# A change to a kernel

A Trainium2 kernel in raw Bass. Each change is traced through the code before it is run; then its result is given, and at the end why.

## The inputs

From the reference program:

~~~python
kernel_name = 'mk_gnn_ffn_d2_gnn_r32_1cc710'
~~~

The reference program's inputs, by name, type and shape:

~~~text
x: float32 [3125, 256]
src: int32 [50000]
dst: int32 [50000]
edge_weight: float32 [50000]
L0_gnn_weight: float32 [256, 256]
L0_gnn_bias: float32 [256]
L0_ffn_W_gat: float32 [256, 16]
L0_ffn_att_src: float32 [4, 4]
L0_ffn_att_dst: float32 [4, 4]
L0_ffn_b_gat: float32 [16]
L0_ffn_ln_gamma: float32 [16]
L0_ffn_ln_beta: float32 [16]
L0_ffn_W1: float32 [4, 256, 512]
L0_ffn_b1: float32 [4, 512]
L0_ffn_W2: float32 [4, 512, 256]
L0_ffn_b2: float32 [4, 256]
L0_ffn_edge_index: int32 [2, 32768]
L1_gnn_W1: float32 [256, 256]
L1_gnn_as1: float32 [4, 64]
L1_gnn_ad1: float32 [4, 64]
L1_gnn_b1: float32 [256]
L1_gnn_W2: float32 [256, 256]
L1_gnn_as2: float32 [4, 64]
L1_gnn_ad2: float32 [4, 64]
L1_gnn_b2: float32 [256]
L1_gnn_WN: float32 [256, 256]
L1_gnn_asN: float32 [4, 64]
L1_gnn_adN: float32 [4, 64]
L1_gnn_bN: float32 [256]
L1_ffn_Wr: float32 [256, 8]
L1_ffn_br: float32 [8]
L1_ffn_W1: float32 [8, 256, 512]
L1_ffn_b1: float32 [8, 512]
L1_ffn_W2: float32 [8, 512, 256]
L1_ffn_b2: float32 [8, 256]
L1_ffn_gamma: float32 [256]
L1_ffn_beta: float32 [256]
~~~

## The kernel

This version passes the check below. Parts that the changes do not touch are left out, as marked.

~~~python
from contextlib import ExitStack
import concourse.bass as bass
from concourse import mybir
P = 128
N = 3125
D = 256
E = 50000
EG = 32768
NT = (N + P - 1) // P
LAST = N - (NT - 1) * P
F = 512
WORK = 17476
# ... lines 13 to 15 left out
GN = 5
HEADS = 4
QD = 4
GROUP = 24
DB = 32
STEP = 2.0 ** 50
NS = 4 * NT
# ... lines 23 to 41 left out
        self.eng, self.sem, self.n, self.base, self.i, self.per = eng, sem, 0, 0, None, 0
# ... lines 43 to 47 left out
    def next(self, ins):
        ins.then_inc(self.sem, 1)
        self.n += 1
        at = self.base + self.n
        self.eng.wait_ge(self.sem, at if self.i is None else self.i * self.per + at)
def setup(nc, block, m, x_in):
    made, zeroed, iotas = m.sem("const_made"), m.sem("x_zeroed"), m.sem("iota_made")
    steps, prefixed = m.sem("setup_steps"), m.sem("setup_prefixed")
    @block.gpsimd
    def _(pool):
        nc.gpsimd.memset(m.ident[:, :], 0.0).then_inc(made, 1)
        nc.gpsimd.memset(m.before[:, :], 1.0).then_inc(made, 1)
        nc.gpsimd.iota(m.iota_i[:, :], pattern=[[1, P]], base=0, channel_multiplier=0).then_inc(iotas, 1)
        nc.gpsimd.iota(m.iota_w[:, :], pattern=[[1, NCF]], base=0, channel_multiplier=0).then_inc(iotas, 1)
        nc.gpsimd.iota(m.pid_i[:, :], pattern=[[1, 2]], base=0, channel_multiplier=1).then_inc(iotas, 1)
        pool.wait_ge(made, 2)
        nc.gpsimd.affine_select(out=m.ident[:, :], in_=m.ident[:, :], compare_op=ALU.not_equal, fill=1.0, base=0,
                                pattern=[[-1, P]], channel_multiplier=1).then_inc(made, 1)
        nc.gpsimd.affine_select(out=m.before[:, :], in_=m.before[:, :], compare_op=ALU.is_gt, fill=0.0, base=0,
                                pattern=[[1, P]], channel_multiplier=-1).then_inc(made, 1)
# ... lines 68 to 88 left out
    def _(sp):
        sp.dma_start(m.x[:, 0:NT - 1, :], x_in[0:(NT - 1) * P, :].rearrange("(t p) d -> p t d", p=P)).then_inc(m.x_loaded, 16)
        sp.wait_ge(zeroed, 1)
        sp.dma_start(m.x[0:LAST, NT - 1, :], x_in[(NT - 1) * P:N, :]).then_inc(m.x_loaded, 16)
# ... lines 93 to 100 left out
    for k, at, n in blocks:
        ins = nc.tensor.transpose(m.psum[1][0:n, k * P:(k + 1) * P], hi[:, at:at + n], m.ident[:, :])
# ... lines 103 to 122 left out
def rank_on_vector(nc, dve, m, chain, fc, groups, keyed, turned, hot, owned, ends, sums, counted, taken, hi, own, nchunk, cend, small, slots):
    blocks = rank_blocks(fc)
    width = len(blocks) * P
    keys = m.rank_keys[:, 0:width]
    ps_before, ps_total, ps_own = m.psum[0][:, 0:NT], m.psum[0][:, 64:64 + NT], m.psum[0][:, 128:128 + NT]
    total, add, total_i = small
# ... lines 129 to 134 left out
    for k, at, n in blocks:
        ins = nc.vector.tensor_copy(keys[0:n, k * P:(k + 1) * P], m.psum[1][0:n, k * P:(k + 1) * P])
    chain.next(ins)
    for slot in slots:
        ins = nc.vector.memset(slot, 0.0)
    mark(0)
    for g in range(groups):
        at = slice(g * NT, (g + 1) * NT)
# ... lines 143 to 164 left out
def place_edges(nc, block, m, name, x_in, key_in, val_in, w_in, rec_dram, record, row, bucket):
# ... lines 166 to 172 left out
    steps, spans, spanned, passed, brought = (m.sem(f"{name}_{s}") for s in ("steps", "spans", "spanned", "passed", "brought"))
    keyed, turned, hot, owned, ends, sums, counted, taken = (
# ... lines 175 to 178 left out
    own, total, nchunk, cend, add = (small[:, k, 0:NT] for k in range(5))
# ... lines 180 to 184 left out
    def _(sp):
        sp.wait_ge(cleared, 1)
        sp.dma_start(key[0:pf, :], key_in[0:pf * fc].rearrange("(p f) -> p f", f=fc)).then_inc(loaded, 16)
        sp.dma_start(key[pf:pf + 1, 0:rest], key_in[pf * fc:edges].rearrange("(p f) -> p f", f=rest)).then_inc(loaded, 16)
        sp.wait_ge(cleared, 2)
        for to, part in ((val, val_in), (w, w_in)):
            sp.dma_start(to[0:pf, :], part[0:pf * fc].rearrange("(p f) -> p f", f=fc)).then_inc(brought, 16)
            sp.dma_start(to[pf:pf + 1, 0:rest], part[pf * fc:edges].rearrange("(p f) -> p f", f=rest)).then_inc(brought, 16)
        sp.wait_ge(cleared, 3)
        for k in range(COPIES):
            sp.dma_start(rec_dram[k][0:dummy, :].rearrange("(p c) k -> p (c k)", p=P), m.empty).then_inc(rec_filled, 16)
    @block.vector
    def _(dve):
        nc.vector.memset(key, NT * P).then_inc(cleared, 1)
        nc.vector.memset(val, 0)
        nc.vector.memset(w, 0.0).then_inc(cleared, 1)
        nc.vector.memset(m.empty, 0.0).then_inc(cleared, 1)
    setup(nc, block, m, x_in)
    @block.sync
    def _(sp):
        sp.wait_ge(rec_filled, 16 * COPIES)
    @block.tensor
    def _(pe):
        rank_on_tensor(nc, pe, m, fc, 1, keyed, turned, hot, owned, ends, sums, counted, taken, hi, own)
        pe.wait_ge(spans, 1)
        nc.tensor.transpose(ps_span, span[:, 0, :], m.ident[:, :]).then_inc(spanned, 1)
        pe.wait_ge(passed, 1)
        nc.tensor.matmul(ps_bucket, m.ones[0:NT, :], past, start=True, stop=True).then_inc(counted, 1)
    @block.vector
    def _(dve):
        chain = Chain(dve, steps)
# ... lines 216 to 237 left out
def place_fine(nc, block, m, name, key_in, val_in, nch, record, bucket, own_hot, starts, trip_count):
# ... lines 239 to 242 left out
    steps, spans, spanned, hots, summed = (m.sem(f"{name}_{s}") for s in ("steps", "spans", "spanned", "hots", "summed"))
    keyed, turned_in, hot, owned, ends, sums, counted, taken = (
# ... lines 245 to 250 left out
    total, add = (small[:, 3 + k, 0:NT] for k in range(2))
# ... lines 252 to 254 left out
    turned = m.fine_turned[0:NS, :]
# ... lines 256 to 258 left out
    def _(sp):
        sp.wait_ge(cleared, 1)
        for to, part in ((key, key_in), (val, val_in)):
            sp.dma_start(to[0:pf, :], part[0:pf * fc].rearrange("(p f) -> p f", f=fc)).then_inc(loaded, 16)
            if rest:
                sp.dma_start(to[pf:pf + 1, 0:rest], part[pf * fc:edges].rearrange("(p f) -> p f", f=rest)).then_inc(loaded, 16)
    @block.tensor
    def _(pe):
        rank_on_tensor(nc, pe, m, fc, 4, keyed, turned_in, hot, owned, ends, sums, counted, taken, hi, own)
        pe.wait_ge(spans, 1)
        nc.tensor.transpose(ps_span[:, 0, :], span[:, 0, :], m.ident[:, :])
        nc.tensor.transpose(ps_span[:, 1, :], span[:, 1, :], m.ident[:, :]).then_inc(spanned, 1)
        pe.wait_ge(hots, 1)
        nc.tensor.matmul(ps_bucket, m.pid_wide[0:NS, :], own_hot, start=True, stop=True)
        nc.tensor.matmul(ps_start, m.ones[0:NS, :], start_hot, start=True, stop=True).then_inc(summed, 1)
    @block.vector
    def _(dve):
        chain = Chain(dve, steps)
# ... lines 277 to 312 left out
        dve.wait_ge(summed, 1)
# ... lines 314 to 319 left out
def permute_edges(nc, block, m, name, edges, nch, record, lows, rows):
    fc, ncol = columns_for(edges), nch
    built, scaled, moved, steps = (m.sem(f"{name}_{s}") for s in ("built", "scaled", "moved", "steps"))
# ... lines 323 to 327 left out
    def _(dve):
        chain = Chain(dve, steps)
        for f in range(fc):
            s = f % PERM
            if f >= PERM:
                dve.wait_ge(moved, f - PERM + 1)
# ... lines 334 to 340 left out
        dve.wait_ge(moved, fc)
# ... lines 342 to 348 left out
    def _(act):
        for f in range(fc):
            if scaled_by_act(f):
                s = f % PERM
                act.wait_ge(built, f + 1)
                nc.scalar.activation(row_hot[s][:, 0, :], m.perm_raw[s], ACT.Copy, scale=high[:, f:f + 1])
                nc.scalar.activation(row_hot[s][:, 1, :], m.perm_raw[s], ACT.Copy, scale=low[:, f:f + 1]).then_inc(scaled, 1)
    @block.tensor
    def _(pe):
        for f in range(fc):
            s = f % PERM
            if scaled_by_act(f):
                pe.wait_ge(scaled, scaled_until(f))
            else:
                pe.wait_ge(built, f + 1)
            for k in range(2):
                ins = nc.tensor.matmul(ps[k], row_hot[s][:, k, :], col_hot[s], start=f == 0, stop=f == fc - 1)
            ins.then_inc(moved, 1)
# ... lines 367 to 370 left out
    def _(pool):
        for f in range(fc):
            s = f % COPIES
            if f >= COPIES:
                pool.wait_ge(sent[s], 16 * (f // COPIES))
            nc.gpsimd.indirect_dma_start(
                out=rec_dram[s], out_offset=bass.IndirectOffsetOnAxis(ap=row[:, f:f + 1], axis=0),
                in_=record[:, f, :], in_offset=None).then_inc(sent[s], 16)
        for s in range(COPIES):
            pool.wait_ge(sent[s], 16 * (fc // COPIES))
def merge_edges(nc, block, m, name, edges, rec_dram, rec, index, ranked):
    ncol = NCS
    steps, back = m.sem(f"{name}_steps"), m.sem(f"{name}_back")
    parts = m.work[:, 0:COPIES * 3 * ncol].rearrange("p (k c) -> p k c", k=COPIES)
    @block.sync
    def _(sp):
        sp.wait_ge(ranked, 1)
        for k in range(COPIES):
            sp.wait_ge(m.scatter_sent[k], 16 * (columns_for(edges) // COPIES))
            sp.dma_start(parts[:, k, :], rec_dram[k][0:P * ncol, :].rearrange("(p c) k -> p (c k)", p=P)).then_inc(back, 16)
    @block.vector
    def _(dve):
        chain = Chain(dve, steps)
        dve.wait_ge(back, 16 * COPIES)
        nc.vector.tensor_tensor(parts[:, 0, :], parts[:, 0, :], parts[:, 1, :], ALU.add)
        chain.next(nc.vector.tensor_tensor(parts[:, 2, :], parts[:, 2, :], parts[:, 3, :], ALU.add))
        chain.next(nc.vector.tensor_copy(m.small[:, 0:1], m.ones[:, 0:1]))
        chain.next(nc.vector.tensor_tensor(rec, parts[:, 0, :], parts[:, 2, :], ALU.add))
        low = rec.rearrange("p (c k) -> p c k", k=3)[:, :, 0]
        nc.vector.tensor_copy(index, rec.rearrange("p (c k) -> p c k", k=3)[:, :, 1])
        chain.next(nc.vector.tensor_scalar(low, low, -1.0, None, ALU.add))
class Norm:
    def __init__(self, m, name, src, dst):
        self.summed, self.squared, self.filled, self.steps, self.done = (
            m.sem(f"{name}_{s}") for s in ("summed", "squared", "filled", "steps", "done"))
        self.mean, self.var, self.std = (m.stats[:, k, 0:NT] for k in range(3))
        self.m, self.src, self.dst = m, src, dst
    def sums(self, nc, chain, g):
        at = slice(g * GN, (g + 1) * GN)
        chain.next(nc.vector.tensor_reduce(self.mean[:, at], self.src[:, at, :], AX.X, ALU.add))
        nc.vector.tensor_scalar(self.mean[:, at], self.mean[:, at], -1.0 / D, None, ALU.mult).then_inc(self.summed, 1)
    def squares(self, nc, act, g):
        at = slice(g * GN, (g + 1) * GN)
        act.wait_ge(self.summed, g + 1)
        for t in range(g * GN, (g + 1) * GN):
            ins = nc.scalar.activation(self.m.squares[:, t % GN, :], self.src[:, t, :], ACT.Square, bias=self.mean[:, t:t + 1],
                                       accum_out=self.var[:, t:t + 1])
        ins.then_inc(self.filled, 1)
        act.wait_ge(self.filled, g + 1)
        nc.scalar.activation(self.std[:, at], self.var[:, at], ACT.Sqrt, scale=1.0 / D, bias=self.m.eps[:, 0:1]).then_inc(self.squared, 1)
    def scale(self, nc, dve, chain, g):
        at = slice(g * GN, (g + 1) * GN)
        dve.wait_ge(self.squared, g + 1)
        chain.next(nc.vector.reciprocal(self.std[:, at], self.std[:, at]))
        for t in range(g * GN, (g + 1) * GN):
            ins = nc.vector.tensor_scalar(self.dst[:, t, :], self.src[:, t, :], self.mean[:, t:t + 1], self.std[:, t:t + 1], ALU.add, ALU.mult)
        ins.then_inc(self.done, 1)
def norm_rows(nc, block, m, norm, loaded=None):
    groups = NT // GN
    @block.vector
    def _(dve):
        chain = Chain(dve, norm.steps)
        if loaded is not None:
            dve.wait_ge(loaded, 32)
        for g in range(groups):
            norm.sums(nc, chain, g)
        dve.wait_ge(norm.summed, groups)
        for g in range(groups):
            norm.scale(nc, dve, chain, g)
        dve.wait_ge(norm.done, groups)
    @block.scalar
# ... lines 442 to 448 stand in the diff
    hw = HEADS * w1
    rw = hw + HEADS if att else width
    loaded, folded, turned, copied, made, taken, stored, atted, at_taken, steps = (
        m.sem(f"{name}_{s}") for s in ("loaded", "folded", "turned", "copied", "made", "taken", "stored", "atted", "attaken", "steps"))
# ... lines 453 to 458 stand in the diff
        return [(src[DB * j:DB * (j + 1), GN * g:GN * (g + 1), h * dh:(h + 1) * dh],
                 of_group[DB * h:DB * (h + 1), :, :].rearrange("p (t j) w -> p t j w", j=4)[:, :, j, 0:dh]) for h in range(HEADS) for j in range(4)]
    TB = 3
    ps_t = [m.psum[j][:, 0:2 * P].rearrange("p (k n) -> p k n", k=2) for j in range(TB)]
    n_w = width + 2 * HEADS if att else width
# ... lines 464 to 473 left out
    def _(sp):
        sp.dma_start(wt[:, :, 0:width], w_in.rearrange("(k p) n -> p k n", p=P)).then_inc(loaded, 16)
        if att:
            sp.dma_start(m.att[:, 0, 0:width], att_src.rearrange("h c -> (h c)").partition_broadcast(P)).then_inc(loaded, 16)
            sp.dma_start(m.att[:, 1, 0:width], att_dst.rearrange("h c -> (h c)").partition_broadcast(P)).then_inc(loaded, 16)
        if bias_in is not None:
            sp.dma_start(m.bias[:, :], bias_in.partition_broadcast(P)).then_inc(loaded, 16)
        for t in range(NT):
            sp.wait_ge(taken, t + 1)
            sp.dma_start(table[t * P:(t + 1) * P, 0:rw], rows[:, t, 0:rw]).then_inc(stored, 16)
        n_stored = NT
        if att:
            sp.wait_ge(at_taken, (NT + 3) // 4)
            sp.dma_start(at_dram[:, :], m.at_rows[0:2 * HEADS, :]).then_inc(stored, 16)
# ... lines 488 to 490 left out
    def _(act):
        def keep_ends(g):
            last = min(4 * g + 4, NT)
# ... lines 494 to 500 stand in the diff
            if prior == 1:
                nc.scalar.activation(turned_tile(t), ps_t[t % TB], ACT.Relu).then_inc(copied, 1)
            else:
                nc.scalar.copy(turned_tile(t), ps_t[t % TB]).then_inc(copied, 1)
# ... lines 505 to 510 left out
    def _(pe):
        def turn(t):
            if t >= TB:
                pe.wait_ge(copied, t - TB + 1)
            if after is not None:
                pe.wait_ge(after, t // GN + 1)
            for k in range(2):
                ins = nc.tensor.transpose(ps_t[t % TB][:, k, :], src[:, t, k * P:(k + 1) * P], m.ident[:, :])
            ins.then_inc(turned, 1)
        def turn_ends(t):
# ... lines 521 to 523 left out
            nc.tensor.transpose(ps_a[t // 4 % 2][:, t % 4 * P:(t % 4 + 1) * P], rows[:, t, rows_ends], m.ident[:, :]).then_inc(atted, 1)
# ... lines 525 to 530 left out
        for t in range(NT):
            if t + 2 < NT:
                turn(t + 2)
            pe.wait_ge(copied, t + 1)
# ... lines 535 to 545 left out
    if prior is not None:
        @block.gpsimd
        def _(pool):
            for g in range(NT // GN):
                pool.wait_ge(scaled, g + 1)
                for out, part in places(g)[:POOLED]:
                    ins = nc.gpsimd.tensor_copy(out, part)
                ins.then_inc(moved, 1)
    @block.vector
    def _(dve):
        chain = Chain(dve, steps)
        def settle(g):
            of, tiles = slice(4 * GN * g, 4 * GN * (g + 1)), slice(GN * g, GN * (g + 1))
# ... lines 559 to 561 left out
            nc.vector.tensor_tensor(sums[:, of, 0:dh], sums[:, of, 0:dh], den.unsqueeze(2).to_broadcast([P, 4 * GN, dh]), ALU.mult).then_inc(scaled, 1)
            dve.wait_ge(scaled, g + 1)
# ... lines 564 to 566 left out
            dve.wait_ge(moved, g + 1)
            if prior == 0:
                nc.vector.scalar_tensor_tensor(src[:, tiles, :], src[:, tiles, :], 0.0, m.xn[:, tiles, :], ALU.max, ALU.add).then_inc(after, 1)
            else:
                dve.sem_inc(after, 1)
        def fold():
            prod = m.prod[:, :, 0:width]
            dve.wait_ge(loaded, 48 if bias_in is None else 64)
# ... lines 575 to 578 left out
        def take(t):
            dve.wait_ge(made, t + 1)
            if not att:
                nc.vector.tensor_copy(rows[:, t, 0:width], ps_h[t % TB]).then_inc(taken, 1)
                return
            heads = rows[:, t, 0:hw].rearrange("p (h w) -> p h w", h=HEADS)
            made_h = ps_h[t % TB][:, 0:width].rearrange("p (h c) -> p h c", h=HEADS)
            if bias_in is None:
                nc.vector.tensor_copy(heads[:, :, 0:dh], made_h)
            else:
                nc.vector.tensor_tensor(heads[:, :, 0:dh], made_h, m.bias[:, :].rearrange("p (h c) -> p h c", h=HEADS), ALU.add)
            nc.vector.tensor_copy(rows[:, t, rows_ends], ps_h[t % TB][:, width:n_w]).then_inc(taken, 1)
        def ones_for(tiles):
            nc.vector.memset(rows[:, tiles, 0:hw].rearrange("p t (h w) -> p t h w", h=HEADS)[:, :, :, dh], 1.0)
        if prior is None:
# ... lines 594 to 600 stand in the diff
            fold()
            settle(1)
            for g in range(NT // GN):
                ones_for(slice(GN * g, GN * (g + 1)))
# ... lines 605 to 608 left out
def sum_edges(nc, block, m, name, table, rec, index, bucket, bias_in, edges, nch, record, lows, sources):
    hot, summed, taken, biased, built, scaled, moved, steps, loaded = (
        m.sem(f"{name}_{s}") for s in ("hot", "summed", "taken", "biased", "built", "scaled", "moved", "steps", "loaded"))
# ... lines 612 to 624 left out
    def _(sp):
        sp.dma_start(m.bias[:, :], bias_in.partition_broadcast(P)).then_inc(loaded, 16)
    @block.vector
    def _(dve):
        def mark(c):
            if c >= PS:
                dve.wait_ge(summed, c - PS + 1)
            nc.vector.tensor_scalar(f.hot[c % PS][:, :], m.iota[:, :], part[:, c, 0:1], part[:, c, 2:3], ALU.is_equal, ALU.mult).then_inc(hot, 1)
        def take(c, b):
            dve.wait_ge(summed, c + 1)
# ... lines 635 to 637 left out
        def build(g):
            s = g % PERM
            if g >= PERM:
                dve.wait_ge(moved, g - PERM + 1)
            nc.vector.tensor_scalar(col_hot[s], m.iota_wide[:, 0:nch], to_col[:, g:g + 1], None, ALU.is_equal)
            nc.vector.tensor_scalar(m.perm_raw[s], m.iota_wide[:, 0:P], to_row[:, g:g + 1], None, ALU.is_equal).then_inc(built, 1)
        def unpack():
            chain = Chain(dve, steps)
            dve.wait_ge(moved, fc)
# ... lines 647 to 655 left out
        nc.vector.tensor_tensor(m.x[:, :, :], m.x[:, :, :], m.bias[:, :].unsqueeze(1).to_broadcast([P, NT, D]), ALU.add).then_inc(biased, 1)
# ... lines 657 to 670 left out
    def _(pool):
        for c in range(NCS):
            if c >= RS:
                pool.wait_ge(summed, c - RS + 1)
            nc.gpsimd.indirect_dma_start(
                out=f.rows[c % RS][:, :], out_offset=None, in_=table,
                in_offset=bass.IndirectOffsetOnAxis(ap=index[:, c:c + 1], axis=0)).then_inc(landed[c % RS], 16)
    @block.scalar
    def _(act):
        for g in range(fc):
            s = g % PERM
            act.wait_ge(built, g + 1)
            nc.scalar.activation(row_hot[s][:, 0, :], m.perm_raw[s], ACT.Copy, scale=high[:, g:g + 1])
            nc.scalar.activation(row_hot[s][:, 1, :], m.perm_raw[s], ACT.Copy, scale=low[:, g:g + 1]).then_inc(scaled, 1)
    @block.tensor
    def _(pe):
        def move(g):
            pe.wait_ge(scaled, g + 1)
            for k in range(2):
                ins = nc.tensor.matmul(ps_moved[k], row_hot[g % PERM][:, k, :], col_hot[g % PERM], start=g == 0, stop=g == fc - 1)
            ins.then_inc(moved, 1)
        for c in range(NCS):
# ... lines 693 to 696 left out
            nc.tensor.matmul(ps[c % PS], f.hot[c % PS][:, :], f.rows[c % RS][:, :], start=True, stop=True).then_inc(summed, 1)
            for g in range(due(c - behind), due(c - behind + 1)):
                move(g)
def attend_edges(nc, block, m, name, width, table, at_dram, nch, lows, rows_in, bucket, own_hot, starts, trip_count):
    dh = width // HEADS
# ... lines 702 to 705 left out
    s_ = lambda n: m.sem(f"{name}_{n}")
    passed, staged, fenced, masked, turned, reduced, lifted, leaked, top, exped, shrunk, turned2, evacd, summed, taken, steps, acc_in, at_in, tabled, ready = (
# ... lines 708 to 725 left out
    def _(sp):
        sp.dma_start(f.at[0:NS, :, :], at_dram.rearrange("q (s d) -> s q d", d=DB)).then_inc(at_in, 16)
        for h in range(HEADS):
            sp.dma_start(acc[DB * h:DB * (h + 1), :, :], table[:, h * w1:(h + 1) * w1].rearrange("(s d) c -> d s c", d=DB)).then_inc(acc_in, 16)
        sp.wait_ge(acc_in, 16 * HEADS)
    @block.gpsimd
    def _(pool):
# ... lines 733 to 742 left out
        trips = pool.value_load(trip_count, min_val=least, max_val=most)
# ... lines 744 to 749 left out
    def _(dve):
# ... lines 751 to 775 left out
        def body(q, k, turn, last=None):
# ... lines 777 to 799 left out
            nc.vector.scalar_tensor_tensor(neg, neg, 0.2, neg, ALU.mult, ALU.min).then_inc(steps, 1)
            if before:
                add_up(q + (-2), s2, 3, b[3])
            dve.wait_ge(steps, q * 3 + 3)
# ... lines 804 to 814 left out
        trips = dve.value_load(trip_count, min_val=least, max_val=most)
# ... lines 816 to 829 left out
    def _(act):
# ... lines 831 to 852 left out
        def back(q, s):
            act.wait_ge(turned2, q * QD + QD)
            if not isinstance(q, int) or q >= 2:
                act.wait_ge(summed, q + (-1))
# ... lines 857 to 870 left out
        trips = act.value_load(trip_count, min_val=least, max_val=most)
# ... lines 872 to 879 left out
    def _(pe):
        def turn(q, s):
# ... lines 882 to 886 left out
            ins.then_inc(turned, 1)
        def turn_back(q, s):
            if not isinstance(q, int) or q >= 2:
                pe.wait_ge(evacd, q + (-1))
            for t in range(QD):
                pe.wait_ge(exped, q * QD + t + 1)
                nc.tensor.transpose(ps_p[s % 2][:, t * P:(t + 1) * P], f.pt[s % 2][:, t, :], m.ident[:, :]).then_inc(turned2, 1)
        def add_rows(q, s):
# ... lines 895 to 901 left out
            ins.then_inc(summed, 1)
# ... lines 903 to 908 left out
        at = f.at[0:NS, :, :].rearrange("p q d -> p (q d)")
        nc.tensor.matmul(ps_self, at[:, 0:P], own_hot, start=True, stop=True)
        nc.tensor.matmul(ps_dst, at[:, P:2 * P], own_hot, start=True, stop=True).then_inc(tabled, 1)
        trips = pe.value_load(trip_count, min_val=least, max_val=most)
# ... lines 913 to 918 left out
        for k in range(U):
            body(trips * U + (U + k), k, last=k)
def attended(nc, m, chain, width):
    dh = width // HEADS
    acc = m.acc[:, :, :].rearrange("p t d -> p (t d)")[:, 0:NS * (dh + 1)].rearrange("p (s w) -> p s w", s=NS)
    den = m.den[:, :, :].rearrange("p t h -> p (t h)")
    chain.next(nc.vector.tensor_scalar(den, acc[:, :, dh], 1e-16, None, ALU.add))
    chain.next(nc.vector.reciprocal(den, den))
    chain.next(nc.vector.tensor_tensor(acc[:, :, 0:dh], acc[:, :, 0:dh], den.unsqueeze(2).to_broadcast([P, NS, dh]), ALU.mult))
    pairs = [(acc[DB * h:DB * (h + 1), :, :].rearrange("p (t j) w -> p t j w", j=4)[:, :, j, 0:dh], h, j) for h in range(HEADS) for j in range(4)]
# ... lines 929 to 963 stand in the diff
        def turned_out(g):
            for j in range(GN):
                t = g * GN + j
                act.wait_ge(turned, t + 1)
                nc.scalar.copy(m.xt[:, :, t * P:(t + 1) * P], ps_t[j]).then_inc(out, 1)
        copies(0)
        copies(1)
        for g in range(groups):
# ... lines 972 to 993 stand in the diff
        norm_chain = Chain(dve, norm.steps)
        def settle(g):
            of = slice(4 * GN * g, 4 * GN * (g + 1))
            den = m.den[:, :, :].rearrange("p t h -> p (t h)")[:, of]
            chain.next(nc.vector.tensor_scalar(den, sums[:, of, dh], 1e-16, None, ALU.add))
# ... lines 999 to 1016 stand in the diff
        for g in range(groups):
            if g + 1 < groups:
                settle(g + 1)
            join(g)
# ... lines 1021 to 1027 stand in the diff
    W = 16
    at = [11100]
    def take(*shape):
        n = 1
        for d in shape:
            n *= d
        v = m.work[:, at[0]:at[0] + n]
# ... lines 1035 to 1048 left out
    def _(sp):
        for k, a in enumerate((b_in, gamma_in, beta_in)):
            sp.dma_start(m.bias[:, k * W:(k + 1) * W], a.partition_broadcast(P)).then_inc(loaded, 16)
    @block.vector
    def _(dve):
        chain = Chain(dve, steps)
# ... lines 1055 to 1074 left out
        nc.vector.tensor_tensor(sc, sc, wide(top, NE), ALU.subtract).then_inc(to_exp, 1)
        chain.next(nc.vector.tensor_scalar(rank, rank, 2.0, None, ALU.is_lt))
        dve.wait_ge(exped, 1)
        chain.next(nc.vector.tensor_tensor(sc, sc, rank, ALU.mult))
# ... lines 1079 to 1090 stand in the diff
    chain.next(nc.vector.tensor_tensor(gt, at_j, at_i, ALU.is_gt))
    chain.next(nc.vector.tensor_tensor(eq, at_j, at_i, ALU.is_equal))
# ... lines 1093 to 1099 stand in the diff
    loaded, steps, logits_in, e1, e1d, e2, e2d, e3, e3d, index, wide_in = (
        m.sem(f"{name}_{s}") for s in ("loaded", "steps", "logits", "e1", "e1d", "e2", "e2d", "e3", "e3d", "index", "wide"))
    got, first = m.expert_got, m.expert_first
    work = m.work
    mu = work[:, 12256:12258]
    muw = work[:, 12300:12300 + 2 * P].rearrange("p (k n) -> p k n", k=2)
    wr = work[:, 12600:12600 + 2 * NE].rearrange("p (k e) -> p k e", k=2)
    br = work[:, 12620:12620 + NE]
# ... lines 1108 to 1118 left out
    def _(sp):
        sp.dma_start(wr, wr_in.rearrange("(k p) e -> p k e", p=P)).then_inc(loaded, 16)
        sp.dma_start(br, br_in.partition_broadcast(P)).then_inc(loaded, 16)
        sp.wait_ge(index, 1)
        for k in range(2):
            e = sp.value_load(chosen[0:1, k:k + 1], min_val=0, max_val=NE - 1)
            sp.dma_start(m.w1[k][:, :, :], w1_in[bass.ds(e, 1), :, :].rearrange("o (k p) f -> p (o k) f", p=P)).then_inc(first[k], 16)
            with nc.allow_non_contiguous_dma(reason="512 biases to the partitions of their features"):
# ... lines 1127 to 1143 stand in the diff
        chain.next(nc.vector.tensor_tensor(rw, ps_logit, br, ALU.add))
        for n, (ready, done) in enumerate(((e1, e1d), (e2, e2d))):
            chain.next(nc.vector.tensor_reduce(top, rw, AX.X, ALU.max))
            nc.vector.tensor_scalar(rw, rw, top, None, ALU.subtract).then_inc(ready, 1)
            dve.wait_ge(done, 1)
# ... lines 1149 to 1164 left out
        nc.vector.tensor_tensor(diff, val[:, 1:2], val[:, 0:1], ALU.subtract).then_inc(e3, 1)
        dve.wait_ge(e3d, 1)
        chain.next(nc.vector.tensor_scalar(tot, diff, 1.0, None, ALU.add))
        chain.next(nc.vector.reciprocal(tot, tot))
# ... lines 1169 to 1182 stand in the diff
    ps_h = [m.psum_all[:, 2 * b:2 * b + 2, 0:half] for b in range(2)]
    ps_y = [m.psum[4 + j % 4][:, 0:D] for j in range(GN)]
    trips = NT // GN
    assert trips % 2 == 1
    KF = F // P
    ht = [m.work[:, s * KF * GN * P:(s + 1) * KF * GN * P].rearrange("p (k n) -> p k n", k=KF) for s in range(2)]
    @block.sync
    def _(sp):
        if params is not None:
            w1_in, b1_in, w2_in, b2_in = params
            for e in range(ne):
# ... lines 1194 to 1196 left out
                sp.dma_start(m.w1[s][:, :, :], w1_in[e].rearrange("(k p) f -> p k f", p=P)).then_inc(loaded[s], 16)
                sp.dma_start(m.w2[s][:, :, :], w2_in[e].rearrange("(k p) d -> p k d", p=P)).then_inc(loaded[s], 16)
                with nc.allow_non_contiguous_dma(reason="512 biases to the partitions of their features"):
                    sp.dma_start(m.b1[s][:, :], b1_in[e].rearrange("(k p) -> p k", p=P)).then_inc(loaded[s], 16)
                sp.dma_start(m.b2[s][:, :], b2_in[e].partition_broadcast(P)).then_inc(loaded[s], 16)
    @block.tensor
    def _(pe):
        def hide(e, i):
            w1 = m.w1[e % 2]
            for f in range(KF):
                pe.wait_ge(gelud, i * KF + (e * trips * KF + f + 1))
# ... lines 1208 to 1212 left out
        def show(e, i, s):
            w2 = m.w2[e % 2]
            pe.wait_ge(gelud, i * KF + (e * trips * KF + KF + 2))
# ... lines 1216 to 1225 left out
        else:
            pe.wait_ge(turned, NT)
# ... lines 1228 to 1245 left out
    def _(act):
        def gelu(e, i, s):
            for f in range(KF):
                act.wait_ge(hidden, i * KF + (e * trips * KF + f + 1))
                act.wait_ge(made, i * GN + (e * NT + 1))
                nc.scalar.activation(ht[s][:, f, :].rearrange("p (a n) -> p a n", a=2), ps_h[f % 2], ACT.Gelu,
                                     bias=m.b1[e % 2][:, f:f + 1]).then_inc(gelud, 1)
        act.sem_inc(gelud, 2)
        for e in range(ne):
# ... lines 1255 to 1258 left out
            if norm is not None and e == ne - 1:
                for i in range(trips):
                    gelu(e, i, (e + i) % 2)
                    if i >= 2:
                        norm.squares(nc, act, i - 2)
# ... lines 1264 to 1269 stand in the diff
            gelu(e, trips - 1, e % 2)
    @block.vector
    def _(dve):
        def add(e, i):
            for j in range(GN):
                t = i * GN + j
                gate = m.gates[:, e, bass.ds(t, 1)]
# ... lines 1277 to 1306 left out
class Finish:
    def __init__(self, m, norm):
        self.loaded, self.based, self.scaled, self.made, self.stored = (m.sem(f"fin_{s}") for s in ("loaded", "based", "scaled", "made", "stored"))
        self.m, self.norm = m, norm
    def begin(self, nc, dve):
        m = self.m
        dve.wait_ge(self.loaded, 32)
        nc.vector.tensor_tensor(m.x[:, :, :], m.x[:, :, :], m.prod[:, 0, :].unsqueeze(1).to_broadcast([P, NT, D]), ALU.add).then_inc(self.based, 1)
        dve.wait_ge(self.based, 1)
    def group(self, nc, dve, g):
        m = self.m
        at = slice(g * GN, (g + 1) * GN)
        dve.wait_ge(self.norm.done, g + 1)
# ... lines 1320 to 1331 stand in the diff
                first, last = g * GN, min((g + 1) * GN, NT - 1)
                sp.dma_start(y_out[first * P:last * P, :].rearrange("(t p) d -> p t d", p=P), m.xn[:, first:last, :]).then_inc(self.stored, 16)
                n_stored += 16
            sp.dma_start(y_out[(NT - 1) * P:N, :], m.xn[0:LAST, NT - 1, :]).then_inc(self.stored, 16)
            sp.wait_ge(self.stored, n_stored + 16)
class Memory:
    turn = 0
    semaphores = None
def memory(nc, ctx):
    m = Memory()
    def sb(name, shape, dt=F32):
        return ctx.enter_context(nc.sbuf_tensor(name, shape, dt))
    m.dma_sem = lambda name: ctx.enter_context(nc.semaphore(name))
    m.x = sb("x", [P, NT, D])
    m.xn = sb("xn", [P, NT, D])
# ... lines 1347 to 1350 left out
    m.work = sb("work", [P, WORK])
# ... lines 1352 to 1383 left out
    m.squares = m.work[:, 9800:9800 + GN * D].rearrange("p (k d) -> p k d", k=GN)
# ... lines 1385 to 1390 left out
    m.trips = sb("trips", [P, 3], I32)
    m.ident, m.before, m.ones, m.iota = (sb(n, [P, P]) for n in ("ident", "before", "ones", "iota"))
    m.iota_i = m.work[:, 0:P].bitcast(I32)
    m.iota_w = m.work[:, 400:400 + NCF].bitcast(I32)
    m.pid_i = m.work[:, 300:302].bitcast(I32)
    m.iotac, m.pid, m.dummy, m.lower = sb("iotac", [P, NCF]), sb("pid", [P, 2]), sb("dummy_rows", [P, 2]), sb("lower", [P, 8, 8])
    m.stats = sb("stats", [P, 3, NT])
    m.eps = sb("eps", [P, 1])
    m.bias, m.prod, m.att = sb("bias", [P, D]), sb("prod", [P, 2, D]), sb("att", [P, 2, D])
# ... lines 1400 to 1406 stand in the diff
    at = [0]
    def view(*shape):
        n = 1
        for d in shape:
            n *= d
        v = m.work[:, at[0]:at[0] + n]
# ... lines 1413 to 1423 left out
    at[0] = 0
# ... lines 1425 to 1431 left out
    f.at = view(2 * HEADS, DB)
# ... lines 1433 to 1436 left out
    at[0] = 8 * GN * P
# ... lines 1438 to 1442 left out
    m.psum_all = ctx.enter_context(nc.psum_tensor("psum", [P, 8, 512], F32))
# ... lines 1444 to 1446 left out
class Stage:
    def __init__(self, nc, m):
        self.nc, self.m = nc, m
        if m.semaphores is None:
            m.semaphores = max(nc.free_semaphores) + 1 - 2 * SEMAPHORES
    def __enter__(self):
# ... lines 1453 to 1456 left out
        m.sem = lambda name: self.ctx.enter_context(nc.semaphore(name, num=next(numbers)))
        self.block = nc.Block()
        block = self.block.__enter__()
        @block.sync
        def _(sp):
            sp.sem_clear(range(other, other + SEMAPHORES))
# ... lines 1463 to 1467 left out
def program(nc, a, y_out):
    with ExitStack() as ctx:
# ... lines 1470 to 1474 left out
        ends_att = nc.dram_tensor("ends_att", [2 * HEADS, NT * P], F32).ap()
        sorted_dram = [nc.dram_tensor(f"sorted{c}", [P * NCS + P, 3], F32).ap() for c in range(COPIES)]
        xn, hidden = m.xn[:, :, :], m.hidden
# ... lines 1478 to 1488 left out
        with Stage(nc, m) as block:
            scatter_edges(nc, block, m, "scatter", E, sorted_dram, m.record, m.row)
            norm = Norm(m, "norm0", m.x[:, :, :], xn)
# ... lines 1492 to 1495 left out
            ranked = m.sem("ranked")
            @block.vector
            def _(dve):
                dve.sem_inc(ranked, 1)
            permute_edges(nc, block, m, "permute2", E, NCF, m.fine_record[1], m.lows[1][:, :], m.sources[1][:, :])
            merge_edges(nc, block, m, "merge", E, sorted_dram, m.rec[:, :], m.index[:, :], ranked)
        with Stage(nc, m) as block:
            sum_edges(nc, block, m, "sum", table_sum, m.rec[:, :], m.index, m.bucket[0], a["L0_gnn_bias"],
# ... lines 1504 to 1537 stand in the diff
        "L1_gnn_b2", "L1_gnn_WN", "L1_gnn_asN", "L1_gnn_adN", "L1_gnn_bN", "L1_ffn_Wr", "L1_ffn_br", "L1_ffn_W1", "L1_ffn_b1",
        "L1_ffn_W2", "L1_ffn_b2", "L1_ffn_gamma", "L1_ffn_beta"]
def kernel(**inputs):
    import numpy as _np
# ... lines 1542 to 1554 left out
~~~

## The check

Each version is built for the chip and then run in the instruction-level simulator with its race detector on. The run must end, and the outputs must be finite and agree with the reference within bounds. A version can fail by a data race, a semaphore race, a deadlock, NaN or inf, wrong values, a read of memory that it has not written, or a refusal by the build. The simulator fills memory that was never written with NaN and refuses most reads of bytes that still belong to an earlier tile.

## Change 1, to the kernel above

~~~diff
--- before.py
+++ after.py
@@ -442,7 +442,7 @@
     def _(act):
         for g in range(groups):
             norm.squares(nc, act, g)
-def project(nc, block, m, name, w_in, width, src, table, att_src=None, att_dst=None, at_dram=None, keep_t=None, after=None, bias_in=None, prior=None):
+def project(nc, block, m, name, w_in, width, src, table, att_src=None, att_dst=None, at_dram=None, keep_t=None, after=None, bias_in=None, prior=None, norm=None):
     att = att_src is not None
     dh = width // HEADS
     w1 = dh + 1 if att else dh
@@ -453,6 +453,8 @@
     POOLED = 6
     if prior is not None:
         scaled, moved, after = (m.sem(f"{name}_{s}") for s in ("scaled", "moved", "settled"))
+    if norm is not None:
+        after = norm.done
     sums = m.acc[:, :, :].rearrange("p t d -> p (t d)")[:, 0:NS * (dh + 1)].rearrange("p (s w) -> p s w", s=NS)
     def places(g):
         of_group = sums[:, 4 * GN * g:4 * GN * (g + 1), :]
@@ -494,7 +496,12 @@
             act.wait_ge(atted, last)
             n = (last - 4 * g) * P
             nc.scalar.copy(m.at_rows[0:2 * HEADS, g * 4 * P:g * 4 * P + n], ps_a[g % 2][:, 0:n]).then_inc(at_taken, 1)
+        if norm is not None:
+            norm.squares(nc, act, 0)
+            norm.squares(nc, act, 1)
         for t in range(NT):
+            if norm is not None and t % GN == 0 and 0 < t // GN < NT // GN - 1:
+                norm.squares(nc, act, t // GN + 1)
             act.wait_ge(turned, t + 1)
             if t >= XS and keep_t is None:
                 act.wait_ge(made, t - XS + 1)
@@ -594,7 +601,14 @@
             if att:
                 ones_for(slice(0, NT))
                 fold()
+            if norm is not None:
+                norm_chain = Chain(dve, norm.steps)
+                for g in range(NT // GN):
+                    norm.sums(nc, norm_chain, g)
+                norm.scale(nc, dve, norm_chain, 0)
             for t in range(NT):
+                if norm is not None and t % GN == 0 and t // GN + 1 < NT // GN:
+                    norm.scale(nc, dve, norm_chain, t // GN + 1)
                 take(t)
         else:
             settle(0)
@@ -929,35 +943,43 @@
     return pairs
 def at_node(out, h, j, dh):
     return out[DB * j:DB * (j + 1), :, h * dh:(h + 1) * dh]
-def finish_layer(nc, block, m, name, norm):
-    steps, scaled, moved, copied, joined, based, turned, out, summed = (
-        m.sem(f"{name}_{s}") for s in ("steps", "scaled", "moved", "copied", "joined", "based", "turned", "out", "summed"))
+def finish_layer(nc, block, m, name, norm, routing):
+    steps, scaled, moved, copied, placed, joined, based, turned, out, summed = (
+        m.sem(f"{name}_{s}") for s in ("steps", "scaled", "moved", "copied", "placed", "joined", "based", "turned", "out", "summed"))
+    HELD = len(m.finish_rows)
     dh = D // HEADS
     groups = NT // GN
-    POOLED, COPIED = 6, 5
+    POOLED, COPIED = 6, 6
+    routing.needs(out, summed)
     sums = m.acc[:, :, :].rearrange("p t d -> p (t d)")[:, 0:NS * (dh + 1)].rearrange("p (s w) -> p s w", s=NS)
     held = m.finish_rows
     ps_t = [m.psum[j][:, 0:2 * P].rearrange("p (k n) -> p k n", k=2) for j in range(GN)]
-    ps_mean = m.psum_all[:, 6:8, 0]
+    ps_mean = routing.ps_mean
     def places(g):
         of_group = sums[:, 4 * GN * g:4 * GN * (g + 1), :]
-        return [(held[g % 2][DB * j:DB * (j + 1), :, h * dh:(h + 1) * dh],
+        return [(held[g % HELD][DB * j:DB * (j + 1), :, h * dh:(h + 1) * dh],
                  of_group[DB * h:DB * (h + 1), :, :].rearrange("p (t j) w -> p t j w", j=4)[:, :, j, 0:dh]) for h in range(HEADS) for j in range(4)]
     @block.gpsimd
     def _(pool):
         for g in range(groups):
             pool.wait_ge(scaled, g + 1)
-            if g >= 2:
-                pool.wait_ge(based, g - 1)
+            if g:
+                pool.wait_ge(joined, g)
+            if g >= HELD:
+                pool.wait_ge(based, g - HELD + 1)
             for to, part in places(g)[:POOLED]:
                 ins = nc.gpsimd.tensor_copy(to, part)
             ins.then_inc(moved, 1)
+            pool.wait_ge(moved, g + 1)
+            pool.wait_ge(copied, g + 1)
+            pool.wait_ge(placed, g + 1)
+            nc.gpsimd.tensor_tensor(held[g % HELD], held[g % HELD], m.xn[:, GN * g:GN * (g + 1), :], ALU.add).then_inc(joined, 1)
     @block.scalar
     def _(act):
         def copies(g):
             act.wait_ge(scaled, g + 1)
-            if g >= 2:
-                act.wait_ge(based, g - 1)
+            if g >= HELD:
+                act.wait_ge(based, g - HELD + 1)
             for to, part in places(g)[POOLED:POOLED + COPIED]:
                 ins = nc.scalar.copy(to, part)
             ins.then_inc(copied, 1)
@@ -972,22 +994,35 @@
             norm.squares(nc, act, g)
             if g + 2 < groups:
                 copies(g + 2)
-            if g:
+            if 0 < g < groups - 1:
                 turned_out(g - 1)
+        routing.on_scalar(act)
+        turned_out(groups - 2)
         turned_out(groups - 1)
     @block.tensor
     def _(pe):
-        for t in range(NT):
-            n = P if t < NT - 1 else LAST
-            pe.wait_ge(norm.done, t // GN + 1)
-            if t >= GN:
-                pe.wait_ge(out, t - GN + 1)
-            for k in range(2):
-                ins = nc.tensor.transpose(ps_t[t % GN][:, k, :], m.xn[:, t, k * P:(k + 1) * P], m.ident[:, :])
-            ins.then_inc(turned, 1)
-            for k in range(2):
-                ins = nc.tensor.matmul(ps_mean[:, k:k + 1], m.xn[0:n, t, k * P:(k + 1) * P], m.ones[0:n, 0:1], start=t == 0, stop=t == NT - 1)
-        ins.then_inc(summed, 1)
+        def column_sums(g):
+            pe.wait_ge(norm.done, g + 1)
+            for t in range(g * GN, (g + 1) * GN):
+                n = P if t < NT - 1 else LAST
+                for k in range(2):
+                    ins = nc.tensor.matmul(ps_mean[:, k:k + 1], m.xn[0:n, t, k * P:(k + 1) * P], m.ones[0:n, 0:1], start=t == 0, stop=t == NT - 1)
+            return ins
+        def transposes(g):
+            for t in range(g * GN, (g + 1) * GN):
+                if t >= GN:
+                    pe.wait_ge(out, t - GN + 1)
+                for k in range(2):
+                    ins = nc.tensor.transpose(ps_t[t % GN][:, k, :], m.xn[:, t, k * P:(k + 1) * P], m.ident[:, :])
+                ins.then_inc(turned, 1)
+        for g in range(groups - 2):
+            column_sums(g)
+            transposes(g)
+        column_sums(groups - 2)
+        column_sums(groups - 1).then_inc(summed, 1)
+        routing.on_tensor(pe)
+        transposes(groups - 2)
+        transposes(groups - 1)
     @block.vector
     def _(dve):
         chain = Chain(dve, steps)
@@ -999,18 +1034,15 @@
             chain.next(nc.vector.reciprocal(den, den))
             nc.vector.tensor_tensor(sums[:, of, 0:dh], sums[:, of, 0:dh], den.unsqueeze(2).to_broadcast([P, 4 * GN, dh]), ALU.mult).then_inc(scaled, 1)
             dve.wait_ge(scaled, g + 1)
-            if g >= 2:
-                dve.wait_ge(based, g - 1)
+            if g >= HELD:
+                dve.wait_ge(based, g - HELD + 1)
             for to, part in places(g)[POOLED + COPIED:]:
                 ins = nc.vector.tensor_copy(to, part)
-            chain.next(ins)
+            ins.then_inc(placed, 1)
         def join(g):
             tiles = slice(GN * g, GN * (g + 1))
-            dve.wait_ge(moved, g + 1)
-            dve.wait_ge(copied, g + 1)
-            nc.vector.tensor_tensor(held[g % 2], held[g % 2], m.xn[:, tiles, :], ALU.add).then_inc(joined, 1)
             dve.wait_ge(joined, g + 1)
-            nc.vector.scalar_tensor_tensor(m.x[:, tiles, :], held[g % 2], 0.0, m.x[:, tiles, :], ALU.max, ALU.add).then_inc(based, 1)
+            nc.vector.scalar_tensor_tensor(m.x[:, tiles, :], held[g % HELD], 0.0, m.x[:, tiles, :], ALU.max, ALU.add).then_inc(based, 1)
             dve.wait_ge(based, g + 1)
             norm.sums(nc, norm_chain, g)
         settle(0)
@@ -1021,7 +1053,8 @@
             if g:
                 norm.scale(nc, dve, norm_chain, g - 1)
         norm.scale(nc, dve, norm_chain, groups - 1)
-    return out, summed, ps_mean
+        routing.on_vector(dve)
+    return out
 def gate_nodes(nc, block, m, name, b_in, gamma_in, beta_in):
     NE = 4
     loaded, steps, var_ready, std_ready, to_exp, exped = (m.sem(f"{name}_{s}") for s in ("loaded", "steps", "var", "std", "toexp", "exped"))
@@ -1079,12 +1112,12 @@
         chain.next(nc.vector.tensor_reduce(tot, sc, AX.X, ALU.add))
         chain.next(nc.vector.reciprocal(tot, tot))
         chain.next(nc.vector.tensor_tensor(m.gates[:, :, :].rearrange("p e t -> p t e"), sc, wide(tot, NE), ALU.mult))
-    @block.scalar
-    def _(act):
+    def on_scalar(act):
         act.wait_ge(var_ready, 1)
         nc.scalar.activation(std, var, ACT.Sqrt).then_inc(std_ready, 1)
         act.wait_ge(to_exp, 1)
         nc.scalar.activation(sc, sc, ACT.Exp).then_inc(exped, 1)
+    return on_scalar
 def rank_of(nc, m, chain, sc, gt, eq, rank, ne, nt):
     at_j = sc.unsqueeze(2).to_broadcast([P, nt, ne, ne])
     at_i = sc.unsqueeze(3).to_broadcast([P, nt, ne, ne])
@@ -1093,7 +1126,10 @@
     chain.next(nc.vector.tensor_tensor(eq, eq, m.lower[:, 0:ne, 0:ne].unsqueeze(1).to_broadcast([P, nt, ne, ne]), ALU.mult))
     chain.next(nc.vector.tensor_tensor(gt, gt, eq, ALU.add))
     chain.next(nc.vector.tensor_reduce(rank, gt, AX.X, ALU.add))
-def route(nc, block, m, name, wr_in, br_in, w1_in, b1_in, w2_in, b2_in, column_sums, ps_mean):
+class Route:
+    def needs(self, turned, column_sums):
+        self.turned, self.column_sums = turned, column_sums
+def route(nc, block, m, name, wr_in, br_in, w1_in, b1_in, w2_in, b2_in):
     NE = 8
     capacity = float(-(-int(N * 1.25) // NE))
     assert capacity == 489.0
@@ -1127,17 +1163,17 @@
                 sp.dma_start(m.b1[k][:, :], b1_in[bass.ds(e, 1), :].rearrange("o (k p) -> p (o k)", p=P)).then_inc(first[k], 16)
             sp.dma_start(m.w2[k][:, :, :], w2_in[bass.ds(e, 1), :, :].rearrange("o (k p) d -> p (o k) d", p=P)).then_inc(got[k], 16)
             sp.dma_start(m.b2[k][:, :], b2_in[bass.ds(e, 1), :].rearrange("o d -> (o d)").partition_broadcast(P)).then_inc(got[k], 16)
-    @block.tensor
-    def _(pe):
+    routing = Route()
+    routing.ps_mean = ps_mean = m.psum_all[:, 6:8, 0]
+    def on_tensor(pe):
         pe.wait_ge(wide_in, 1)
         pe.wait_ge(loaded, 32)
         for k in range(2):
             ins = nc.tensor.matmul(ps_logit, muw[:, k, :], wr[:, k, :], start=k == 0, stop=k == 1)
         ins.then_inc(logits_in, 1)
-    @block.vector
-    def _(dve):
+    def on_vector(dve):
         chain = Chain(dve, steps)
-        dve.wait_ge(column_sums, 1)
+        dve.wait_ge(routing.column_sums, 1)
         chain.next(nc.vector.tensor_scalar(mu, ps_mean, 1.0 / N, None, ALU.mult))
         nc.vector.tensor_copy(muw, mu.unsqueeze(2).to_broadcast([P, 2, P])).then_inc(wide_in, 1)
         dve.wait_ge(logits_in, 1)
@@ -1169,14 +1205,16 @@
         chain.next(nc.vector.tensor_copy(m.gates[:, 0, :], tot.to_broadcast([P, NT])))
         chain.next(nc.vector.tensor_tensor(tot, tot, diff, ALU.mult))
         chain.next(nc.vector.tensor_copy(m.gates[:, 1, :], tot.to_broadcast([P, NT])))
-    @block.scalar
-    def _(act):
+    def on_scalar(act):
         for ready, done in ((e1, e1d), (e2, e2d)):
             act.wait_ge(ready, 1)
             nc.scalar.activation(ex, rw, ACT.Exp).then_inc(done, 1)
         act.wait_ge(e3, 1)
         nc.scalar.activation(diff, diff, ACT.Exp).then_inc(e3d, 1)
-def experts(nc, block, m, name, ne, out, params=None, turned=None, norm=None, end=None):
+        nc.scalar.activation(m.idle[:, 0:1], m.ones[:, 0:1], ACT.Gelu)
+    routing.on_tensor, routing.on_vector, routing.on_scalar = on_tensor, on_vector, on_scalar
+    return routing
+def experts(nc, block, m, name, ne, out, params=None, turned=None, norm=None, end=None, gates=None):
     loaded = [m.sem(f"{name}_loaded{s}") for s in range(2)]
     hidden, gelud, made, added, biased = (m.sem(f"{name}_{s}") for s in ("hidden", "gelud", "made", "added", "biased"))
     half = GN * P // 2
@@ -1264,6 +1302,12 @@
                 for g in range(trips - 2, trips):
                     norm.squares(nc, act, g)
                 continue
+            if gates is not None and e == 0:
+                for i in range(trips):
+                    gelu(e, i, (e + i) % 2)
+                    if i == 0:
+                        gates(act)
+                continue
             with act.Fori(0, trips // 2) as i:
                 for u in range(2):
                     gelu(e, i * 2 + u, (e + u) % 2)
@@ -1320,12 +1364,16 @@
         nc.vector.tensor_tensor(m.xn[:, at, :], m.xn[:, at, :], m.bias[:, :].unsqueeze(1).to_broadcast([P, GN, D]), ALU.mult).then_inc(self.scaled, 1)
         dve.wait_ge(self.scaled, g + 1)
         nc.vector.tensor_tensor(m.xn[:, at, :], m.xn[:, at, :], m.x[:, at, :], ALU.add).then_inc(self.made, 1)
-    def store(self, block, gamma_in, beta_in, y_out):
+    def load(self, block, gamma_in, beta_in):
         m = self.m
         @block.sync
         def _(sp):
             sp.dma_start(m.bias[:, :], gamma_in.partition_broadcast(P)).then_inc(self.loaded, 16)
             sp.dma_start(m.prod[:, 0, :], beta_in.partition_broadcast(P)).then_inc(self.loaded, 16)
+    def store(self, block, y_out):
+        m = self.m
+        @block.sync
+        def _(sp):
             n_stored = 0
             for g in range(NT // GN):
                 sp.wait_ge(self.made, g + 1)
@@ -1400,7 +1448,7 @@
     m.small, m.idle = sb("small", [P, 16]), sb("idle", [P, 1])
     m.gates = sb("gates", [P, 4, NT])
     m.expert_rows = sb("expert_rows", [P, 14], I32)
-    m.finish_rows = [m.work[:, b:b + GN * D].rearrange("p (t d) -> p t d", t=GN) for b in (12900, 12900 + GN * D)]
+    m.finish_rows = [m.work[:, b:b + GN * D].rearrange("p (t d) -> p t d", t=GN) for b in (0, GN * D, 2 * GN * D)]
     m.slot_xt = [m.work[:, 256 * j:256 * (j + 1)].rearrange("p (k n) -> p k n", k=2) for j in range(4)]
     m.w_mat = m.work[:, 1100:1100 + 2 * (D + 2 * HEADS)].rearrange("p (k n) -> p k n", k=2)
     m.at_rows = m.work[:, 2000:2000 + NT * P]
@@ -1504,34 +1552,31 @@
                       EG, NCFG, m.fine_record[0], m.lows[0][:, :], m.sources[0][:, :])
         with Stage(nc, m) as block:
             norm = Norm(m, "norm1", m.x[:, :, :], xn)
-            norm_rows(nc, block, m, norm)
             project(nc, block, m, "gate", a["L0_ffn_W_gat"], 16, m.xn, table_gate, a["L0_ffn_att_src"], a["L0_ffn_att_dst"], ends_gate, keep_t=m.xt,
-                    after=norm.done)
+                    norm=norm)
         with Stage(nc, m) as block:
             attend_edges(nc, block, m, "gatt", 16, table_gate, ends_gate, NCFG, m.lows[0], m.sources[0], m.bucket[1], m.own_hot[0][0:NS, :],
                          m.starts[0][:, :], m.trips[0:1, 1:2])
         with Stage(nc, m) as block:
-            gate_nodes(nc, block, m, "gates", a["L0_ffn_b_gat"], a["L0_ffn_ln_gamma"], a["L0_ffn_ln_beta"])
-            experts(nc, block, m, "ffn0", 4, m.x, (a["L0_ffn_W1"], a["L0_ffn_b1"], a["L0_ffn_W2"], a["L0_ffn_b2"]))
+            gates = gate_nodes(nc, block, m, "gates", a["L0_ffn_b_gat"], a["L0_ffn_ln_gamma"], a["L0_ffn_ln_beta"])
+            experts(nc, block, m, "ffn0", 4, m.x, (a["L0_ffn_W1"], a["L0_ffn_b1"], a["L0_ffn_W2"], a["L0_ffn_b2"]), gates=gates,
+                    norm=Norm(m, "norm2", m.x[:, :, :], xn))
         layers = (("W1", "as1", "ad1", "b1"), ("W2", "as2", "ad2", "b2"), ("WN", "asN", "adN", "bN"))
         for k, (w, att_src, att_dst, b) in enumerate(layers):
             with Stage(nc, m) as block:
-                if k == 0:
-                    norm = Norm(m, "norm2", m.x[:, :, :], xn)
-                    norm_rows(nc, block, m, norm)
                 project(nc, block, m, f"l{k}p", a["L1_gnn_" + w], D, m.xn if k == 0 else hidden, table_att,
-                        a["L1_gnn_" + att_src], a["L1_gnn_" + att_dst], ends_att, after=None if k else norm.done, bias_in=a["L1_gnn_" + b], prior=k - 1 if k else None)
+                        a["L1_gnn_" + att_src], a["L1_gnn_" + att_dst], ends_att, bias_in=a["L1_gnn_" + b], prior=k - 1 if k else None)
             with Stage(nc, m) as block:
                 attend_edges(nc, block, m, f"l{k}e", D, table_att, ends_att, NCF, m.lows[1], m.sources[1], m.bucket[2], m.own_hot[1][0:NS, :],
                              m.starts[1][:, :], m.trips[0:1, 2:3])
         with Stage(nc, m) as block:
-            turned, column_sums, ps_mean = finish_layer(nc, block, m, "finish", Norm(m, "norm3", m.x[:, :, :], xn))
-            route(nc, block, m, "route", a["L1_ffn_Wr"], a["L1_ffn_br"], a["L1_ffn_W1"], a["L1_ffn_b1"], a["L1_ffn_W2"], a["L1_ffn_b2"],
-                  column_sums, ps_mean)
             norm = Norm(m, "norm4", xn, xn)
             end = Finish(m, norm)
+            end.load(block, a["L1_ffn_gamma"], a["L1_ffn_beta"])
+            routing = route(nc, block, m, "route", a["L1_ffn_Wr"], a["L1_ffn_br"], a["L1_ffn_W1"], a["L1_ffn_b1"], a["L1_ffn_W2"], a["L1_ffn_b2"])
+            turned = finish_layer(nc, block, m, "finish", Norm(m, "norm3", m.x[:, :, :], xn), routing)
             experts(nc, block, m, "ffn1", 2, m.xn, turned=turned, norm=norm, end=end)
-            end.store(block, a["L1_ffn_gamma"], a["L1_ffn_beta"], y_out)
+            end.store(block, y_out)
 _INS = ["x", "src", "dst", "edge_weight", "L0_gnn_weight", "L0_gnn_bias", "L0_ffn_W_gat", "L0_ffn_att_src", "L0_ffn_att_dst",
         "L0_ffn_b_gat", "L0_ffn_ln_gamma", "L0_ffn_ln_beta", "L0_ffn_W1", "L0_ffn_b1", "L0_ffn_W2", "L0_ffn_b2",
         "L0_ffn_edge_index", "L1_gnn_W1", "L1_gnn_as1", "L1_gnn_ad1", "L1_gnn_b1", "L1_gnn_W2", "L1_gnn_as2", "L1_gnn_ad2",
~~~

### Trace

1. Hunks in order.
   - `project` gains `norm`: `after = norm.done`, `squares` goes into the ACT part, and `sums`/`scale` go into the DVE part.
   - `finish_layer`: three held buffers, the add moved to Pool, new semaphore `placed`, `COPIED` 6, PE split into `column_sums` and `transposes`, and route callbacks.
   - `gate_nodes` returns its ACT part as a function; `route` returns its ACT, PE and DVE parts as functions on a `Route`.
   - `experts` gains `gates`, called after the first gelu trip.
   - `Finish.load` is split from `store`.
   - `finish_rows` moves to work 0, 1280 and 2560, ending at 3840.
   - `program`: norm1 goes into `project`, norm2 into the ffn0 experts.

2. `project`, names. `after` is set before `pe.wait_ge(after, t // GN + 1)`. Only the gate call passes `norm`, and there `prior` is None. For k=0, `after` stays None; xn must come from the ffn0 stage, which now owns norm2.

3. `project`, trips by hand (NT=25, five groups). DVE runs all five `sums`, then `scale(0)`, which needs `squared` 1. At t=0 it runs `scale(1)`, which needs `squared` 2. ACT runs `squares(0)` and `squares(1)` before any turned tile, so both arrive.
   - Middle: DVE at t=5 wants `squared` 3. ACT gives it at its own t=5, after copying tiles 0 to 4, which need only `done` 1. PE's `turn(10)` comes at its t=8 and needs `scale(2)`, issued after `take(4)`. No cycle appears.
   - Last: `squares(4)` comes at ACT t=15 and `scale(4)` at DVE t=15. The guard `0 < t // GN < 4` gives groups 2, 3 and 4 exactly once. `scale` reads `mean` on DVE: its wait on `squared` implies ACT waited for `summed`.

4. Does `squares` meet the rows now? `m.squares` is work 9800 to 11080, and `ones_for`/`take` now run while ACT writes it. Formerly `dve.wait_ge(norm.done, groups)` kept them apart. The definition of `rows` is left out; the printed pieces, `w_mat` 1100 to 1628 and `at_rows` 2000 to 5200, lie below. This remains an unplaced risk.

5. `finish_layer`, waits by hand, HELD=3.
   - g=0: DVE scales and increments `placed`; ACT `copies(0)` gives `copied` 1; Pool copies, waits `moved`, `copied` and `placed`, adds, and gives `joined` 1. DVE `settle(1)` precedes `join(0)`, with no wait between that could block.
   - g=2: `copies(2)` follows `squares(0)`, which needs `summed` from `join(0)`. Served.
   - g=3: `copies(3)`, `settle(3)` and Pool wait `based` 1, given by `join(0)`. g=4 waits `based` 2, from `join(1)`; DVE reaches `settle(4)` after `join(2)`.
   - The removed DVE waits on `moved` and `copied` reappear on Pool, and the removed `chain.next(ins)` is replaced by `placed`. Pool's read across partitions copied by other Q7 cores is covered by `pool.wait_ge(moved, g + 1)`, as the Trainium skill's GPSIMD page asks.
   - Pool's add has only SBUF operands, so its lack of PSUM access does not arise.

6. The tail. ACT runs `turned_out(0)`, `(1)` and `(2)` at g=1, 2 and 3; PE's loop covers groups 0 to 2, so these are fed. After `squares(4)`, ACT enters `on_scalar`, waiting `e1`. DVE reaches `on_vector` after `scale(4)` and waits `summed`; PE gives it after `column_sums(4)`, which needs `done` 5. PE then runs logits, then `transposes(3)`: t=15 needs `out` 11, and 15 are there. No cycle.

7. PSUM. Transposes use banks 0 to 4, and `ps_mean` one column each of banks 6 and 7. The mean groups open at t=0 while transposes fill other banks, so no `first_mm` clears their bits. Can logits collide with the late transposes? The bank of `ps_logit` is left out. Before the change its matmul already ran unordered with ACT's last reads of `ps_t`, so a bank there would already have collided.

8. Held buffers against `ht`: 0 to 2560 and 2560 to 5120 overlap them. The first ffn1 gelu waits `hidden`, and `hide` sits behind `pe.wait_ge(turned, NT)`, that is `out` 25, which follows `done` 5 and every `based`. Closed by that chain.

9. xn in ffn1. Formerly `summed` followed all transposes, so DVE's later writes to xn were ordered after them. Now `summed` and `logits_in` precede `transposes(3)` and `(4)`. Does the experts' DVE write xn early? `add` consumes `show` results, made behind `turned` NT, so the accumulation is ordered. A bias write counted by `biased` may precede that; those lines are left out. `routing.turned` is stored and no printed line reads it. This is the sharpest open risk, a data race if such a write reaches the tiles that `transposes(3)` and `(4)` read.

10. `gates` in ffn0. ACT runs `gelu(0,0)` before the Sqrt and Exp that DVE's gating awaits. `gelu(0,0)` needs `hidden` and `made` 1; the initial credit of `made` is unseen, but was already needed before any `show`. DVE then adds after gating. Trips 0 to 4 each run once with slot i%2, as the Fori did. gate work starts at 11100, past `squares`.

11. norm2 in ffn0: src m.x is `out`, dst xn is unused there since tokens come from xt. The DVE part with `end=None` is left out; the signature gives both defaults.

12. `load` moves gamma and beta to the start of the stage. The printed parts of finish and route read neither `m.bias` nor `m.prod`. One extra semaphore, `placed`; the limit is unseen.

13. No printed line fails. The riskiest new access is DVE's write of xn beside PE's late transposes, closed in the printed part by `pe.wait_ge(turned, NT)` ahead of `made`. Forecast: it likely passes; if not, a data race is likeliest, in step 9 or step 4.

Verdict before the run: it passes the check (chance of passing: 54 in 100).

### Result

The version passed the check. It also gave the right result on a Trainium2 chip.

## Why change 1 passed

A near version failed with a data race:

~~~text
RaceCondition: Serialization hazard (Pool instruction with Q7 core 2 writing SBUF partitions 32-47 then Pool instruction with Q7 core 0 writing SBUF partitions 32-47): the earlier instruction is Pool instruction #2542 and engine Pool is only synchronized with Pool instructions through #2541 when the current instruction issues; two Q7 cores both reading, or both writing, the same 16 SBUF partitions at the same time can corrupt data and hang the Pool engine (seen on trn2 hardware). Make the Pool engine wait for the earlier instruction's completion before it issues the current one.
Earlier instruction:
[cut]
~~~

From that version to this one:

~~~diff
--- before.py
+++ after.py
@@ -964,4 +964,6 @@
         for g in range(groups):
             pool.wait_ge(scaled, g + 1)
+            if g:
+                pool.wait_ge(joined, g)
             if g >= HELD:
                 pool.wait_ge(based, g - HELD + 1)
@@ -995,5 +997,4 @@
             if 0 < g < groups - 1:
                 turned_out(g - 1)
-        turned_out(groups - 3)
         routing.on_scalar(act)
         turned_out(groups - 2)
~~~

The easiest place to break is Pool's new add in `finish_layer`. `nc.gpsimd.tensor_tensor(held[g % HELD], ...)` spans all 128 partitions, so Q7 core 2 writes partitions 32-47. The next trip's `tensor_copy` with j=1 writes `held[g % HELD][DB * j:DB * (j + 1), ...]`, whose start is partition 32, so core 0 writes 32-47. The two use different held buffers, so `based` does not order them. `scaled` can already be ahead, because DVE runs `settle(g + 1)` before `join(g)`.

The added `if g:` / `pool.wait_ge(joined, g)` makes trip g wait for the add of trip g-1. The near version lacked it. The other line that differs, a second `turned_out(groups - 3)`, runs on ACT and orders nothing on Pool. Its message names exactly these shapes, core 2 then core 0 on 32-47; the add followed by the next trip's j=1 copy is the likely pair, since the operands are cut.

The deciding rule comes from the message: two Q7 cores may not both read or both write the same 16 partitions at once. The Trainium skill's GPSIMD page supplies the reason, that consecutive Pool instructions are no barrier between cores. Inside a trip the copies start at multiples of 32 and span 32 partitions, so cores 0 and 1 keep the same halves of each block. `pool.wait_ge(moved, g + 1)` separates them from the add. The version also gave the right result on the chip.

The trace in hindsight. The forecast was right. Step 4 is false in one part: DVE issues `ones_for` before `norm.sums`, and `squares` waits for `summed`, so only `take` runs beside ACT's writes of `m.squares`. Step 12 undercounts: `placed` is the one new name, but the ffn0 stage also gains the five semaphores of `norm2`, and each stage draws its own numbers. Step 5 came closest to deciding it: it closed the copies-to-add direction with `pool.wait_ge(moved, g + 1)`, but never examined add-to-next-copies and never named `pool.wait_ge(joined, g)`, the line that the near version lacked. Its waits recount correctly: `based` 1 at g=3 and 2 at g=4; step 6's `out` 11 at t=15 too.

Steps 4, 7, 9 and 11 leaned on left-out lines (`rows`, `ps_logit`, the `biased` write, the DVE part of norm2). Step 7 also skipped DVE's read of `ps_logit` beside the late transposes. The simulator's pass shows no detected race in these places; the chip run showed only a right result.

To carry over. When a full-width Pool instruction is added to a loop of Pool instructions on partition slices that start elsewhere, check that Pool waits for completion in both directions, including from the last instruction of one trip to the first ones of the next, even where the buffers differ.
